# A change to a kernel

A Trainium2 kernel in raw Bass. Each change is traced through the code before it is run; then its result is given, and at the end why.

## The inputs

From the reference program:

~~~python
kernel_name = 'mk_cond_resid_d2_seqx_r4_60f772'
~~~

The reference program's inputs, by name, type and shape:

~~~text
x: float32 [4, 512, 512]
cond_2048: float32 [4, 512]
L0_cond_W_emb: float32 [512, 1024]
L0_cond_b_emb: float32 [1024]
L0_cond_g_norm: float32 [512]
L0_cond_W_qkv: float32 [512, 1536]
L0_cond_g_q: float32 [32]
L0_cond_g_k: float32 [32]
L0_cond_W_out: float32 [512, 512]
L1_cond_W_ih: float32 [512, 1536]
L1_cond_W_hh: float32 [512, 1536]
L1_cond_b_ih: float32 [1536]
L1_cond_b_hh: float32 [1536]
~~~

## The kernel

This version passes the check below. Parts that the changes do not touch are left out, as marked.

~~~python
from contextlib import ExitStack
import concourse.bass as bass
from concourse import mybir
ALU = mybir.AluOpType
ACT = mybir.ActivationFunctionType
F32 = mybir.dt.float32
AX_X = mybir.AxisListType.X
P = 128
B, T, D = 4, 512, 512
HEADS = 16
DH = D // HEADS
KT = D // P
TT = T // P
G = HEADS // 4
EPS = 1e-6
BLK = P // B
QD = 32
N_TILES = G * TT
N_QUADS = G * TT
LAG = 5
N_SLOTS = N_QUADS + LAG + 1
OUT_STEP = BLK - 1
def attention_gru_kernel(nc, x, cond, W_emb, b_emb, g_norm, W_qkv, g_q, g_k, W_out,
                         W_ih, W_hh, b_ih, b_hh, out):
    with ExitStack() as ctx:
        def sb(name, shape):
            return ctx.enter_context(nc.sbuf_tensor(name, shape, F32))
        def sem(name):
            return ctx.enter_context(nc.semaphore(name))
        wqkv = sb("wqkv", [P, KT, 3 * D])
        wout = sb("wout", [P, KT, D])
        wih = sb("wih", [P, KT, 3 * D])
        whh = sb("whh", [P, KT, 3 * D])
        ident = sb("ident", [P, P])
        gq_s = sb("gq_s", [P, 1])
        gk = sb("gk", [P, 1])
        condT = sb("condT", [P, KT, B])
        bembT = sb("bembT", [P, 2 * KT])
        gnT = sb("gnT", [P, KT])
# ... lines 40 to 42 left out
        brz2 = sb("brz2", [P, 2 * D])
        bhn = sb("bhn", [P, D])
        binT = sb("binT", [P, KT])
        half_neg = sb("half_neg", [P, 8])
        x1T = sb("x1T", [P, KT, B, T])
        wemb = x1T[:].rearrange("p k b t -> p (k b t)")[:, 0:KT * 2 * D].rearrange("p (k n) -> p k n", k=KT)
        xb = sb("xb", [P, TT, D])
        xr = sb("xr", [P, TT, D])
        xnT = sb("xnT", [P, KT, T])
        xT = sb("xT", [P, KT, T])
        ssq = sb("ssq", [P, TT])
        ms = sb("ms", [P, TT])
        rstd = sb("rstd", [P, TT])
        sq = sb("sq", [P, 2, 2 * P])
        qk_ss = sb("qk_ss", [P, 2, 8])
        qk_ms = sb("qk_ms", [P, 2, 8])
        qk_rs = sb("qk_rs", [P, 2, 8])
        qn = sb("qn", [P, 2, 2 * P])
        qkT = sb("qkT", [P, 2, 2, T])
        v_sb = sb("v_sb", [P, G, TT, P])
        probs = sb("probs", [P, 4, T])
        probsT = sb("probsT", [P, 4, TT, P])
        negmax = sb("negmax", [P, 2, 4])
        sums = sb("sums", [P, 2, 4])
        rexp = sb("rexp", [P, P])
        rT_sb = sb("rT_sb", [P, T])
        oT = sb("oT", [P, G, T])
        xr_flat = xr[:].rearrange("p a b -> p (a b)")
        xb_flat = xb[:].rearrange("p a b -> p (a b)")
# ... lines 72 to 88 left out
        ps = ctx.enter_context(nc.psum_tensor("ps", [P, 8, 512], F32))
        SC, PO, PJ, PM = (0, 1, 2, 3), 4, (5, 6), 7
        RQ, Z, RV, ZT, GR, GZ, GN, PH = range(8)
# ... lines 92 to 94 left out
        (ld_cond, ld_emb, ld_wqkv, ld_wout, ld_wih, ld_whh, ld_bias, ld_x, ld_g, st_out) = (
            sem(n) for n in ("ld_cond", "ld_emb", "ld_wqkv", "ld_wout", "ld_wih", "ld_whh", "ld_bias",
                             "ld_x", "ld_g", "st_out"))
        s = {n: sem(n) for n in (
            "ident_zero", "ident_ready", "half_ready", "emb_done", "bemb1", "mod_ready", "gq_ready",
            "ssq_done", "ms_done", "rstd_done", "modb_ready", "xr_ready", "xn_ps", "xnT_ready", "x_ps",
            "xT_ready", "out_sent", "pool_waited",
            "proj_done", "sq_done", "ss_done", "qkms_done", "qkrs_done", "qn_done", "tqk_done", "qkT_ready",
            "s_done", "max_done", "exp_done", "pt_done", "ptev_dve", "ptev_act",
            "rexp_done", "rtr_done", "r_ready", "pv_done", "oT_ready", "ox_ready", "y_done", "x1_ready",
            "brz_ready", "gi_const", "x1blk_ready", "gi_done", "gi_ready", "gin_ready", "inject_done",
# ... lines 106 to 112 left out
        def _(sp):
            nat = lambda w: w.rearrange("(k p) n -> p k n", p=P)
            for k in range(KT):
                sp.dma_start(condT[:, k, :], cond[:, P * k:P * k + P].rearrange("b p -> p b"),
                             allow_slow_non_contiguous=True).then_inc(ld_cond, 16)
            sp.dma_start(bembT[:], b_emb.rearrange("(k p) -> p k", p=P), allow_slow_non_contiguous=True).then_inc(ld_cond, 16)
            sp.dma_start(gnT[:], g_norm.rearrange("(k p) -> p k", p=P), allow_slow_non_contiguous=True).then_inc(ld_cond, 16)
            sp.dma_start(xb[:], x[0].rearrange("(t p) f -> p t f", p=P)).then_inc(ld_x, 16)
            sp.dma_start(wemb, nat(W_emb)).then_inc(ld_emb, 16)
            for hh in range(4):
                sp.dma_start(gq_s[QD * hh:QD * hh + QD, :], g_q.rearrange("(d o) -> d o", o=1)).then_inc(ld_g, 16)
                sp.dma_start(gk[QD * hh:QD * hh + QD, :], g_k.rearrange("(d o) -> d o", o=1)).then_inc(ld_g, 16)
            with sp.Fori(0, B - 1) as b:
                sp.wait_ge(s["xT_ready"], sp.snap(b * KT + KT))
                sp.dma_start(xb[:], x[bass.ds(b + 1, 1), :, :].rearrange("o (t p) f -> p (o t) f", p=P)).then_inc(ld_x, 16)
            with sp.Fori(0, T // BLK) as m:
                sp.wait_ge(s["outrow_ready"], sp.snap(m + 3))
                for b in range(B):
                    sp.dma_start(out[b, bass.ds(m * BLK, BLK), :], out_rows[BLK * b:BLK * b + BLK, :]).then_inc(st_out, 16)
                sp.wait_ge(st_out, sp.snap(m * (16 * B) + 16 * B))
                sp.sem_inc(s["out_sent"], 1)
            sp.wait_ge(st_out, 16 * B * T // BLK)
        @block.gpsimd
        def _(pool):
            def await_on_pool(semaphore, value):
                pool.wait_ge(semaphore, value)
                pool.sem_inc(s["pool_waited"], 1)
            pool.dma_start(wqkv[:], W_qkv.rearrange("(k p) n -> p k n", p=P)).then_inc(ld_wqkv, 16)
            nc.gpsimd.memset(ident[:], 0.0).then_inc(s["ident_zero"], 1)
            pool.wait_ge(s["ident_zero"], 1)
            nc.gpsimd.affine_select(out=ident[:], in_=ident[:], compare_op=ALU.not_equal, fill=1.0, base=0,
                                    pattern=[[-1, P]], channel_multiplier=1).then_inc(s["ident_ready"], 1)
            nc.gpsimd.memset(half_neg[:], -0.5).then_inc(s["half_ready"], 1)
            pool.dma_start(wout[:], W_out.rearrange("(k p) n -> p k n", p=P)).then_inc(ld_wout, 16)
            pool.dma_start(wih[:], W_ih.rearrange("(k p) n -> p k n", p=P)).then_inc(ld_wih, 16)
            pool.dma_start(whh[:], W_hh.rearrange("(k p) n -> p k n", p=P)).then_inc(ld_whh, 16)
            pool.dma_start(binT[:], b_ih[2 * D:3 * D].rearrange("(k p) -> p k", p=P),
                           allow_slow_non_contiguous=True).then_inc(ld_bias, 16)
            pool.dma_start(brz[:], b_ih[0:2 * D].partition_broadcast(P)).then_inc(ld_bias, 16)
            pool.dma_start(brz2[:], b_hh[0:2 * D].partition_broadcast(P)).then_inc(ld_bias, 16)
            pool.dma_start(bhn[:], b_hh[2 * D:3 * D].partition_broadcast(P)).then_inc(ld_bias, 16)
            pool.wait_ge(s["half_ready"], 1)
            with pool.Fori(0, B) as b:
                b1 = pool.snap(b + 1)
                await_on_pool(s["ssq_done"], b1)
                nc.gpsimd.tensor_scalar(ms[:], ssq[:], 1.0 / D, EPS, ALU.mult, ALU.add).then_inc(s["ms_done"], 1)
                await_on_pool(s["ms_done"], b1)
                nc.gpsimd.tensor_tensor(rstd[:], ms[:], half_neg[:, 0:TT], ALU.pow).then_inc(s["rstd_done"], 1)
                for n in range(N_TILES):
                    n1 = pool.snap(b * N_TILES + (n + 1))
                    await_on_pool(s["ss_done"], n1)
                    nc.gpsimd.tensor_scalar(qk_ms[:, n % 2], qk_ss[:, n % 2], 1.0 / DH, EPS, ALU.mult, ALU.add).then_inc(s["qkms_done"], 1)
                    await_on_pool(s["qkms_done"], n1)
                    nc.gpsimd.tensor_tensor(qk_rs[:, n % 2], qk_ms[:, n % 2], half_neg[:], ALU.pow).then_inc(s["qkrs_done"], 1)
                await_on_pool(s["oT_ready"], pool.snap(b * G + (G + 1)))
                await_on_pool(s["xT_ready"], pool.snap(b * KT + KT))
                nc.gpsimd.tensor_tensor(xT[:].rearrange("p k t -> p (k t)"), xT[:].rearrange("p k t -> p (k t)"),
                                        oT[:].rearrange("p k t -> p (k t)"), ALU.add).then_inc(s["ox_ready"], 1)
            def copy_x1(first):
                nc.gpsimd.tensor_copy(x1_blk.rearrange("p c (b t) -> p (c b) t", b=B),
                                      x1T[:].rearrange("p c b t -> p (c b) t")[:, :, bass.ds(first, BLK)]
                                      ).then_inc(s["x1blk_ready"], 1)
            await_on_pool(s["x1_ready"], (B + 1) * KT)
            copy_x1(0)
            await_on_pool(s["gi_done"], 1)
            copy_x1(BLK)
            with pool.Fori(0, T // BLK) as m:
                await_on_pool(s["gi_done"], pool.snap(m + 2))
                copy_x1((m + 2) % (T // BLK) * BLK)
                await_on_pool(s["outblk_done"], pool.snap(m * BLK + BLK))
                await_on_pool(s["outT_done"], pool.snap(m + 1))
                nc.gpsimd.tensor_copy(out_full, out_blk.rearrange("p u r -> p (u r)")).then_inc(s["outfull_ready"], 1)
        @block.tensor
        def _(pe):
            def transpose(dst, src):
                return nc.tensor.transpose(dst, src, ident[:])
# ... lines 189 to 191 left out
            for c in range(2 * KT):
                for k in range(KT):
                    last = nc.tensor.matmul(ps[:, PM, B * c:B * c + B], wemb[:, k, P * c:P * c + P], condT[:, k, :],
                                            start=(k == 0), stop=(k == KT - 1))
            last.then_inc(s["emb_done"], 1)
            pe.wait_ge(s["mod_ready"], 1)
            with pe.Fori(0, B) as b:
                for c in range(KT):
                    pe.wait_ge(s["x1_ready"], pe.snap(b * KT + (c + 1)))
                    for t in range(TT):
                        if c == 0:
                            pe.wait_ge(s["xr_ready"], pe.snap(b * TT + (t + 1)))
                        last = transpose(ps[:, SC[c], P * t:P * t + P], xr[:, t, P * c:P * c + P])
                    last.then_inc(s["xn_ps"], 1)
                for c in range(KT):
                    pe.wait_ge(s["xnT_ready"], pe.snap(b * KT + (c + 1)))
                    for t in range(TT):
                        last = transpose(ps[:, SC[c], P * t:P * t + P], xb[:, t, P * c:P * c + P])
                    last.then_inc(s["x_ps"], 1)
                pe.wait_ge(ld_wqkv, 16)
                for slot in range(N_SLOTS):
                    n, m = slot, slot - LAG
                    if 0 <= m < N_QUADS:
                        g, q = divmod(m, TT)
                        if q == 0:
                            pe.wait_ge(s["qkT_ready"], pe.snap(b * N_TILES + (TT * g + TT)))
                        for hh in range(4):
                            if m == 0:
                                pe.wait_ge(s["xT_ready"], pe.snap(b * KT + (hh + 1)))
                            elif hh < 2:
                                pe.wait_ge(s["ptev_dve"], pe.snap(b * (2 * N_QUADS) + (2 * m - 1 + hh)))
                            else:
                                pe.wait_ge(s["ptev_act"], pe.snap(b * (2 * N_QUADS) + (2 * m - 3 + hh)))
                            r = slice(QD * hh, QD * hh + QD)
                            nc.tensor.matmul(ps[:, SC[hh], :], qkT[r, g % 2, 0, P * q:P * q + P], qkT[r, g % 2, 1, :],
                                             start=True, stop=True, tile_position=(QD * hh, 0)).then_inc(s["s_done"], 1)
                    if 0 <= m - 1 < N_QUADS:
                        g, q = divmod(m - 1, TT)
                        u1 = b * N_QUADS + m
                        if q == 0:
                            pe.wait_ge(s["oT_ready"], pe.snap(b * G + (g + 1)))
                        pe.wait_ge(s["rexp_done"], pe.snap(u1))
                        pe.wait_ge(s["qkT_ready"], pe.snap(b * N_TILES + min(slot - 1, N_TILES)))
                        transpose(ps[:, PM, 0:P], rexp[:]).then_inc(s["rtr_done"], 1)
                        pe.wait_ge(s["ptev_dve"], pe.snap(b * (2 * N_QUADS) + 2 * m))
                        pe.wait_ge(s["ptev_act"], pe.snap(b * (2 * N_QUADS) + 2 * m))
                        for kc in range(TT):
                            for hh in range(4):
                                last = nc.tensor.matmul(
                                    ps[QD * hh:QD * hh + QD, PO, P * q:P * q + P],
                                    v_sb[:, g, kc, QD * hh:QD * hh + QD], probsT[:, hh, kc, :],
                                    start=(kc == 0), stop=(kc == TT - 1), tile_position=(0, QD * hh))
                        last.then_inc(s["pv_done"], 1)
                    if n < N_TILES:
                        g, t = divmod(n, TT)
                        if n == 0:
                            pe.wait_ge(s["xnT_ready"], pe.snap(b * KT + KT))
                        pe.wait_ge(s["qn_done"], pe.snap(b * N_TILES + (n + 1)))
                        for k in range(KT):
                            last = nc.tensor.matmul(ps[:, PJ[n % 2], 0:3 * P], xnT[:, k, P * t:P * t + P],
                                                    wqkv[:, k, :].rearrange("p (a g n) -> p a g n", a=3, g=G)[:, :, g, :],
                                                    start=(k == 0), stop=(k == KT - 1))
                        last.then_inc(s["proj_done"], 1)
                    if 1 <= n <= N_TILES:
                        pe.wait_ge(s["qn_done"], pe.snap(b * N_TILES + (n + 2)))
                        if n >= 2:
                            pe.wait_ge(s["qkT_ready"], pe.snap(b * N_TILES + (n - 1)))
                        if 0 <= m - 1:
                            pe.wait_ge(s["r_ready"], pe.snap(b * N_QUADS + m))
                        transpose(ps[:, PM, 0:P], qn[:, (n - 1) % 2, 0:P])
                        transpose(ps[:, PM, P:2 * P], qn[:, (n - 1) % 2, P:2 * P]).then_inc(s["tqk_done"], 1)
                    if 0 <= m < N_QUADS:
                        for hh in range(4):
                            pe.wait_ge(s["exp_done"], pe.snap(b * (4 * N_QUADS) + (4 * m + hh + 1)))
                            for kc in range(TT):
                                last = transpose(ps[:, SC[hh], P * kc:P * kc + P], probs[:, hh, P * kc:P * kc + P])
                            last.then_inc(s["pt_done"], 1)
                pe.wait_ge(ld_wout, 16)
                pe.wait_ge(s["oT_ready"], pe.snap(b * G + (G + 1)))
                for c in range(KT):
                    for k in range(KT):
                        last = nc.tensor.matmul(ps[:, SC[c], :], wout[:, k, P * c:P * c + P], oT[:, k, :],
                                                start=(k == 0), stop=(k == KT - 1))
                    last.then_inc(s["y_done"], 1)
            pe.wait_ge(ld_wih, 16)
            pe.wait_ge(ld_whh, 16)
            GI_PIECES = [(gate, c, k) for gate in range(3) for c in range(KT) for k in range(KT)]
            def gi_pieces(pieces):
                for gate, c, k in pieces:
                    cols = slice(D * gate + P * c, D * gate + P * c + P)
                    lhsT, rhs = (wih[:, k, cols], x1_blk[:, k, :]) if gate == 2 else (x1_blk[:, k, :], wih[:, k, cols])
                    last = nc.tensor.matmul(ps[:, (GR, GZ, GN)[gate], P * c:P * c + P], lhsT, rhs,
                                            start=(k == 0), stop=(k == KT - 1))
                return last
            def pieces_of(u):
                return GI_PIECES[len(GI_PIECES) * u // (BLK - 1):len(GI_PIECES) * (u + 1) // (BLK - 1)]
            def inject(bank, width, gates, u):
                for j in range(4):
                    last = nc.tensor.matmul(ps[QD * j:QD * j + B, bank, 0:width], ident[:, u::BLK], gate_cols(gi, gates, j),
                                            start=True, stop=False, tile_position=(0, QD * j))
                return last
            def add_hidden_side(bank, width, gates, prev):
                for k in range(KT):
                    for j in range(4):
                        last = nc.tensor.matmul(ps[QD * j:QD * j + B, bank, 0:width], prev[:, B * k:B * k + B],
                                                gate_cols(whh[:, k, :], gates, j), start=False, stop=(k == KT - 1),
                                                tile_position=(0, QD * j))
                return last
            R_AND_N, Z_ONLY = slice(0, 3, 2), 1
            def output_rows():
                for c in range(KT):
                    last = transpose(ps[:, PH, P * c:P * c + P], out_full[:, P * c:P * c + P])
                return last
# ... lines 305 to 312 left out
            with pe.Fori(0, T // BLK) as m:
                for u in range(BLK):
# ... lines 315 to 328 left out
                    if u == BLK - 2:
                        last.then_inc(s["gi_done"], 1)
                    pe.wait_ge(s["zT_done"], t2)
                    inject(Z, P, Z_ONLY, (u + 1) % BLK).then_inc(s["inject_done"], 1)
# ... lines 333 to 339 left out
        @block.scalar
        def _(act):
            act.wait_ge(ld_g, 128)
            nc.scalar.mul(gq_s[:], gq_s[:], DH ** -0.5).then_inc(s["gq_ready"], 1)
            with act.Fori(0, B) as b:
                b1 = act.snap(b + 1)
                act.wait_ge(ld_x, act.snap(b * 16 + 16))
                for t in range(TT):
                    last = nc.scalar.activation(probs[:, t, :], xb[:, t, :], ACT.Square, accum_out=ssq[:, t:t + 1])
                last.then_inc(s["ssq_done"], 1)
                for c in range(KT):
                    act.wait_ge(s["x_ps"], act.snap(b * KT + (c + 1)))
                    if c == 0:
                        act.wait_ge(s["x1_ready"], act.snap(b * KT + KT))
                    nc.scalar.activation(xT[:, c, :], ps[:, SC[c], :], ACT.Copy).then_inc(s["xT_ready"], 1)
                act.wait_ge(s["gq_ready"], 1)
                for slot in range(N_SLOTS):
                    n, m = slot, slot - LAG
                    if 0 <= m - 1 < N_QUADS:
                        g, q = divmod(m - 1, TT)
                        act.wait_ge(s["rtr_done"], act.snap(b * N_QUADS + m))
                        nc.scalar.activation(rT_sb[:, P * q:P * q + P], ps[:, PM, 0:P], ACT.Copy).then_inc(s["r_ready"], 1)
                    if 0 <= m < N_QUADS:
                        for hh in range(4):
                            act.wait_ge(s["max_done"], act.snap(b * (4 * N_QUADS) + (4 * m + hh + 1)))
                            nc.scalar.activation(probs[:, hh, :], ps[:, SC[hh], :], ACT.Exp,
                                                 bias=negmax[:, m % 2, hh:hh + 1],
                                                 accum_out=sums[:, m % 2, hh:hh + 1]).then_inc(s["exp_done"], 1)
                    if n < N_TILES:
                        g, t = divmod(n, TT)
                        act.wait_ge(s["proj_done"], act.snap(b * N_TILES + (n + 1)))
                        nc.scalar.activation(v_sb[:, g, t, :], ps[:, PJ[n % 2], 2 * P:3 * P], ACT.Copy)
                        nc.scalar.activation(sq[:, n % 2, :], ps[:, PJ[n % 2], 0:2 * P], ACT.Square).then_inc(s["sq_done"], 1)
                    if 1 <= n <= N_TILES:
                        g, t = divmod(n - 1, TT)
                        act.wait_ge(s["tqk_done"], act.snap(b * N_TILES + n))
                        nc.scalar.activation(qkT[:, g % 2, 0, P * t:P * t + P], ps[:, PM, 0:P], ACT.Copy, scale=gq_s[:])
                        nc.scalar.activation(qkT[:, g % 2, 1, P * t:P * t + P], ps[:, PM, P:2 * P], ACT.Copy,
                                             scale=gk[:]).then_inc(s["qkT_ready"], 1)
                    if 0 <= m < N_QUADS:
                        for hh in (2, 3):
                            act.wait_ge(s["pt_done"], act.snap(b * (4 * N_QUADS) + (4 * m + hh + 1)))
                            nc.scalar.activation(probsT[:, hh, :, :].rearrange("p k q -> p (k q)"), ps[:, SC[hh], :],
                                                 ACT.Copy).then_inc(s["ptev_act"], 1)
            act.wait_ge(ld_bias, 16 * 4)
            def evacuate_gi_n():
                for c in range(KT):
                    last = nc.scalar.activation(gi_nT[:, :, B * c:B * c + B].rearrange("p t b -> p b t"),
                                                ps[:, GN, P * c:P * c + P].rearrange("p (b t) -> p b t", b=B),
                                                ACT.Identity, bias=binT[:, c:c + 1])
                return last
            def evacuate_rows():
                return nc.scalar.activation(out_rows, ps[:, PH, :], ACT.Copy)
            act.wait_ge(s["gi_done"], 1)
            evacuate_gi_n().then_inc(s["gin_ready"], 1)
            with act.Fori(0, T // BLK) as m:
                for u in range(BLK):
# ... lines 397 to 399 left out
                    nc.scalar.activation(b4(t_r[:]), from_block(rT_ps), ACT.Tanh, scale=0.5).then_inc(s["tr_done"], 1)
                    act.wait_ge(s["v_done"], t1)
                    nc.scalar.activation(n_new[:], v_ps, ACT.Tanh).then_inc(s["n_done"], 1)
                    act.wait_ge(s["zT_done"], t2)
                    nc.scalar.activation(b4(t_z[:]), from_block(zT_ps), ACT.Tanh, scale=0.5).then_inc(s["tz_done"], 1)
                act.wait_ge(s["gi_done"], act.snap(m + 2))
                evacuate_gi_n().then_inc(s["gin_ready"], 1)
                act.wait_ge(s["outT_done"], act.snap(m + 1))
                act.wait_ge(s["out_sent"], act.snap(m + 1))
                evacuate_rows().then_inc(s["outrow_ready"], 1)
            act.wait_ge(s["outT_done"], T // BLK + 1)
            act.wait_ge(s["out_sent"], T // BLK + 1)
            evacuate_rows().then_inc(s["outrow_ready"], 1)
        @block.vector
        def _(dve):
            prime = (("x1_ready", KT), ("qn_done", 2), ("oT_ready", 1), ("outrow_ready", 1), ("out_sent", 2))
            for name, count in prime:
                dve.sem_inc(s[name], count)
            dve.wait_ge(ld_cond, 16 * (KT + 2))
            nc.vector.tensor_scalar_add(bembT[:, 0:KT], bembT[:, 0:KT], 1.0).then_inc(s["bemb1"], 1)
            dve.wait_ge(s["emb_done"], 1)
            dve.wait_ge(s["bemb1"], 1)
            for c in range(KT):
                nc.vector.tensor_scalar(mod_all[:, :, c], ps[:, PM, B * c:B * c + B], bembT[:, c:c + 1], gnT[:, c:c + 1],
                                        ALU.add, ALU.mult)
                last = nc.vector.tensor_scalar(mod_all[:, :, KT + c], ps[:, PM, B * (KT + c):B * (KT + c) + B],
                                               bembT[:, KT + c:KT + c + 1], None, ALU.add)
            last.then_inc(s["mod_ready"], 1)
            dve.wait_ge(s["mod_ready"], 1)
            with dve.Fori(0, B) as b:
                nc.vector.tensor_copy(mod_b[:].rearrange("p (o n) -> p o n", o=1),
                                      mod_all[:, bass.ds(b, 1), :]).then_inc(s["modb_ready"], 1)
                dve.wait_ge(s["rstd_done"], dve.snap(b + 1))
                for t in range(TT):
                    nc.vector.tensor_scalar(xr[:, t, :], xb[:, t, :], rstd[:, t:t + 1], None, ALU.mult).then_inc(s["xr_ready"], 1)
                dve.wait_ge(s["modb_ready"], dve.snap(b + 1))
                for c in range(KT):
                    dve.wait_ge(s["xn_ps"], dve.snap(b * KT + (c + 1)))
                    nc.vector.tensor_scalar(xnT[:, c, :], ps[:, SC[c], :], mod_b[:, c:c + 1], mod_b[:, KT + c:KT + c + 1],
                                            ALU.mult, ALU.add).then_inc(s["xnT_ready"], 1)
                for slot in range(N_SLOTS):
                    n, m = slot, slot - LAG
                    if 0 <= m < N_QUADS:
                        for hh in range(4):
                            dve.wait_ge(s["s_done"], dve.snap(b * (4 * N_QUADS) + (4 * m + hh + 1)))
                            nc.vector.reduce_max(negmax[:, m % 2, hh:hh + 1], ps[:, SC[hh], :], AX_X,
                                                 negate=True).then_inc(s["max_done"], 1)
                    if 1 <= n <= N_TILES:
                        i = n - 1
                        dve.wait_ge(s["qkrs_done"], dve.snap(b * N_TILES + n))
                        nc.vector.tensor_tensor(
                            qn[:, i % 2, :].rearrange("p (h d) -> p h d", d=DH),
                            ps[:, PJ[i % 2], 0:2 * P].rearrange("p (h d) -> p h d", d=DH),
                            qk_rs[:, i % 2, :].unsqueeze(2).broadcast_to([P, 8, DH]), ALU.mult).then_inc(s["qn_done"], 1)
                    if 0 <= m - 1 < N_QUADS and (m - 1) % TT == TT - 1:
                        dve.wait_ge(s["pv_done"], dve.snap(b * N_QUADS + m))
                        dve.wait_ge(s["r_ready"], dve.snap(b * N_QUADS + m))
                        nc.vector.tensor_tensor(oT[:, (m - 1) // TT, :], ps[:, PO, :], rT_sb[:], ALU.mult).then_inc(s["oT_ready"], 1)
                    if 0 <= m < N_QUADS:
                        dve.wait_ge(s["exp_done"], dve.snap(b * (4 * N_QUADS) + (4 * m + 4)))
                        if m > 0:
                            dve.wait_ge(s["rtr_done"], dve.snap(b * N_QUADS + m))
                        nc.vector.reciprocal(rexp[:].rearrange("p (h d) -> p h d", d=DH),
                                             sums[:, m % 2, :].unsqueeze(2).broadcast_to([P, 4, DH])).then_inc(s["rexp_done"], 1)
                        for hh in (0, 1):
                            dve.wait_ge(s["pt_done"], dve.snap(b * (4 * N_QUADS) + (4 * m + hh + 1)))
                            nc.vector.tensor_copy(probsT[:, hh, :, :].rearrange("p k q -> p (k q)"),
                                                  ps[:, SC[hh], :]).then_inc(s["ptev_dve"], 1)
                    if n < N_TILES:
                        dve.wait_ge(s["sq_done"], dve.snap(b * N_TILES + (n + 1)))
                        nc.vector.reduce_sum(qk_ss[:, n % 2, :], sq[:, n % 2, :].rearrange("p (h d) -> p h d", d=DH),
                                             AX_X).then_inc(s["ss_done"], 1)
                dve.wait_ge(s["ox_ready"], dve.snap(b + 1))
                for c in range(KT):
                    dve.wait_ge(s["y_done"], dve.snap(b * KT + (c + 1)))
                    nc.vector.tensor_tensor(x1T[:, c, bass.ds(b, 1), :], ps[:, SC[c]:SC[c] + 1, :], xT[:, c:c + 1, :],
                                            ALU.add).then_inc(s["x1_ready"], 1)
            dve.wait_ge(s["x1_ready"], (B + 1) * KT)
            dve.wait_ge(ld_bias, 16 * 4)
            nc.vector.tensor_tensor(brz[:], brz[:], brz2[:], ALU.add).then_inc(s["brz_ready"], 1)
            nc.vector.tensor_copy(gi[:, 2 * D:3 * D], bhn[:]).then_inc(s["gi_const"], 1)
            nc.vector.memset(ps[:, RQ, :], 0.0).then_inc(s["qT_done"], 1)
# ... lines 482 to 484 left out
            dve.wait_ge(s["brz_ready"], 1)
            def evacuate_gi_rz():
                nc.vector.tensor_tensor(gi[:, 0:D], ps[:, GR, :], brz[:, 0:D], ALU.add)
                return nc.vector.tensor_tensor(gi[:, D:2 * D], ps[:, GZ, :], brz[:, D:2 * D], ALU.add)
# ... lines 489 to 531 left out
_INS = ["x", "cond_2048", "L0_cond_W_emb", "L0_cond_b_emb", "L0_cond_g_norm", "L0_cond_W_qkv", "L0_cond_g_q",
        "L0_cond_g_k", "L0_cond_W_out", "L1_cond_W_ih", "L1_cond_W_hh", "L1_cond_b_ih", "L1_cond_b_hh"]
def kernel(**inputs):
# ... lines 535 to 540 left out
    for name in _INS:
        a = _np.ascontiguousarray(inputs[name])
        arrays[f"in_{name}"] = a
        args.append(nc.dram_tensor(f"in_{name}", a.shape, _mybir.dt.from_np(a.dtype), kind="ExternalInput").ap())
    args.append(nc.dram_tensor("out_0", (B, T, D), F32, kind="ExternalOutput").ap())
# ... lines 546 to 549 left out
~~~

## The check

Each version is built for the chip and then run in the instruction-level simulator with its race detector on. The run must end, and the outputs must be finite and agree with the reference within bounds. A version can fail by a data race, a semaphore race, a deadlock, NaN or inf, wrong values, a read of memory that it has not written, or a refusal by the build. The simulator fills memory that was never written with NaN and refuses most reads of bytes that still belong to an earlier tile.

## Change 1, to the kernel above

~~~diff
--- before.py
+++ after.py
@@ -17,7 +17,7 @@
 QD = 32
 N_TILES = G * TT
 N_QUADS = G * TT
-LAG = 5
+LAG = 6
 N_SLOTS = N_QUADS + LAG + 1
 OUT_STEP = BLK - 1
 def attention_gru_kernel(nc, x, cond, W_emb, b_emb, g_norm, W_qkv, g_q, g_k, W_out,
@@ -32,8 +32,8 @@
         wih = sb("wih", [P, KT, 3 * D])
         whh = sb("whh", [P, KT, 3 * D])
         ident = sb("ident", [P, P])
-        gq_s = sb("gq_s", [P, 1])
-        gk = sb("gk", [P, 1])
+        gq = sb("gq", [P, 1])
+        gk_s = sb("gk_s", [P, 1])
         condT = sb("condT", [P, KT, B])
         bembT = sb("bembT", [P, 2 * KT])
         gnT = sb("gnT", [P, KT])
@@ -43,7 +43,6 @@
         brz2 = sb("brz2", [P, 2 * D])
         bhn = sb("bhn", [P, D])
         binT = sb("binT", [P, KT])
-        half_neg = sb("half_neg", [P, 8])
         x1T = sb("x1T", [P, KT, B, T])
         wemb = x1T[:].rearrange("p k b t -> p (k b t)")[:, 0:KT * 2 * D].rearrange("p (k n) -> p k n", k=KT)
         xb = sb("xb", [P, TT, D])
@@ -52,6 +51,7 @@
         xT = sb("xT", [P, KT, T])
         ssq = sb("ssq", [P, TT])
         ms = sb("ms", [P, TT])
+        half_neg = sb("half_neg", [P, 8])
         rstd = sb("rstd", [P, TT])
         sq = sb("sq", [P, 2, 2 * P])
         qk_ss = sb("qk_ss", [P, 2, 8])
@@ -64,8 +64,9 @@
         probsT = sb("probsT", [P, 4, TT, P])
         negmax = sb("negmax", [P, 2, 4])
         sums = sb("sums", [P, 2, 4])
+        recip = sb("recip", [P, 4])
         rexp = sb("rexp", [P, P])
-        rT_sb = sb("rT_sb", [P, T])
+        rT_sb = sb("rT_sb", [P, 2, T])
         oT = sb("oT", [P, G, T])
         xr_flat = xr[:].rearrange("p a b -> p (a b)")
         xb_flat = xb[:].rearrange("p a b -> p (a b)")
@@ -96,10 +97,10 @@
             sem(n) for n in ("ld_cond", "ld_emb", "ld_wqkv", "ld_wout", "ld_wih", "ld_whh", "ld_bias",
                              "ld_x", "ld_g", "st_out"))
         s = {n: sem(n) for n in (
-            "ident_zero", "ident_ready", "half_ready", "emb_done", "bemb1", "mod_ready", "gq_ready",
-            "ssq_done", "ms_done", "rstd_done", "modb_ready", "xr_ready", "xn_ps", "xnT_ready", "x_ps",
+            "ident_zero", "ident_ready", "emb_done", "bemb1", "gn_ready", "mod_ready", "gk_ready",
+            "ssq_done", "rstd_done", "modb_ready", "xr_ready", "xn_ps", "xnT_ready", "x_ps",
             "xT_ready", "out_sent", "pool_waited",
-            "proj_done", "sq_done", "ss_done", "qkms_done", "qkrs_done", "qn_done", "tqk_done", "qkT_ready",
+            "proj_done", "sq_done", "ss_done", "recip_done", "half_ready", "ms_done", "qkms_done", "qkrs_done", "qn_done", "tqk_done", "qkT_ready",
             "s_done", "max_done", "exp_done", "pt_done", "ptev_dve", "ptev_act",
             "rexp_done", "rtr_done", "r_ready", "pv_done", "oT_ready", "ox_ready", "y_done", "x1_ready",
             "brz_ready", "gi_const", "x1blk_ready", "gi_done", "gi_ready", "gin_ready", "inject_done",
@@ -120,8 +121,8 @@
             sp.dma_start(xb[:], x[0].rearrange("(t p) f -> p t f", p=P)).then_inc(ld_x, 16)
             sp.dma_start(wemb, nat(W_emb)).then_inc(ld_emb, 16)
             for hh in range(4):
-                sp.dma_start(gq_s[QD * hh:QD * hh + QD, :], g_q.rearrange("(d o) -> d o", o=1)).then_inc(ld_g, 16)
-                sp.dma_start(gk[QD * hh:QD * hh + QD, :], g_k.rearrange("(d o) -> d o", o=1)).then_inc(ld_g, 16)
+                sp.dma_start(gq[QD * hh:QD * hh + QD, :], g_q.rearrange("(d o) -> d o", o=1)).then_inc(ld_g, 16)
+                sp.dma_start(gk_s[QD * hh:QD * hh + QD, :], g_k.rearrange("(d o) -> d o", o=1)).then_inc(ld_g, 16)
             with sp.Fori(0, B - 1) as b:
                 sp.wait_ge(s["xT_ready"], sp.snap(b * KT + KT))
                 sp.dma_start(xb[:], x[bass.ds(b + 1, 1), :, :].rearrange("o (t p) f -> p (o t) f", p=P)).then_inc(ld_x, 16)
@@ -155,13 +156,13 @@
             with pool.Fori(0, B) as b:
                 b1 = pool.snap(b + 1)
                 await_on_pool(s["ssq_done"], b1)
-                nc.gpsimd.tensor_scalar(ms[:], ssq[:], 1.0 / D, EPS, ALU.mult, ALU.add).then_inc(s["ms_done"], 1)
+                nc.gpsimd.tensor_scalar(ms[:], ssq[:], D * EPS, None, ALU.add).then_inc(s["ms_done"], 1)
                 await_on_pool(s["ms_done"], b1)
                 nc.gpsimd.tensor_tensor(rstd[:], ms[:], half_neg[:, 0:TT], ALU.pow).then_inc(s["rstd_done"], 1)
                 for n in range(N_TILES):
                     n1 = pool.snap(b * N_TILES + (n + 1))
                     await_on_pool(s["ss_done"], n1)
-                    nc.gpsimd.tensor_scalar(qk_ms[:, n % 2], qk_ss[:, n % 2], 1.0 / DH, EPS, ALU.mult, ALU.add).then_inc(s["qkms_done"], 1)
+                    nc.gpsimd.tensor_scalar(qk_ms[:, n % 2], qk_ss[:, n % 2], DH * EPS, None, ALU.add).then_inc(s["qkms_done"], 1)
                     await_on_pool(s["qkms_done"], n1)
                     nc.gpsimd.tensor_tensor(qk_rs[:, n % 2], qk_ms[:, n % 2], half_neg[:], ALU.pow).then_inc(s["qkrs_done"], 1)
                 await_on_pool(s["oT_ready"], pool.snap(b * G + (G + 1)))
@@ -210,7 +211,19 @@
                     last.then_inc(s["x_ps"], 1)
                 pe.wait_ge(ld_wqkv, 16)
                 for slot in range(N_SLOTS):
-                    n, m = slot, slot - LAG
+                    n, i, m = slot, slot - 2, slot - LAG
+                    if 0 <= m - 1 < N_QUADS or 0 <= i < N_TILES:
+                        if 0 <= m - 2:
+                            pe.wait_ge(s["r_ready"], pe.snap(b * N_QUADS + (m - 1)))
+                        if 1 <= i:
+                            pe.wait_ge(s["qkT_ready"], pe.snap(b * N_TILES + min(i, N_TILES)))
+                    if 0 <= m - 1 < N_QUADS:
+                        pe.wait_ge(s["rexp_done"], pe.snap(b * N_QUADS + m))
+                        transpose(ps[:, PM, 2 * P:3 * P], rexp[:]).then_inc(s["rtr_done"], 1)
+                    if 0 <= i < N_TILES:
+                        pe.wait_ge(s["qn_done"], pe.snap(b * N_TILES + (i + 3)))
+                        transpose(ps[:, PM, 0:P], qn[:, i % 2, 0:P])
+                        transpose(ps[:, PM, P:2 * P], qn[:, i % 2, P:2 * P]).then_inc(s["tqk_done"], 1)
                     if 0 <= m < N_QUADS:
                         g, q = divmod(m, TT)
                         if q == 0:
@@ -227,12 +240,8 @@
                                              start=True, stop=True, tile_position=(QD * hh, 0)).then_inc(s["s_done"], 1)
                     if 0 <= m - 1 < N_QUADS:
                         g, q = divmod(m - 1, TT)
-                        u1 = b * N_QUADS + m
                         if q == 0:
                             pe.wait_ge(s["oT_ready"], pe.snap(b * G + (g + 1)))
-                        pe.wait_ge(s["rexp_done"], pe.snap(u1))
-                        pe.wait_ge(s["qkT_ready"], pe.snap(b * N_TILES + min(slot - 1, N_TILES)))
-                        transpose(ps[:, PM, 0:P], rexp[:]).then_inc(s["rtr_done"], 1)
                         pe.wait_ge(s["ptev_dve"], pe.snap(b * (2 * N_QUADS) + 2 * m))
                         pe.wait_ge(s["ptev_act"], pe.snap(b * (2 * N_QUADS) + 2 * m))
                         for kc in range(TT):
@@ -242,30 +251,27 @@
                                     v_sb[:, g, kc, QD * hh:QD * hh + QD], probsT[:, hh, kc, :],
                                     start=(kc == 0), stop=(kc == TT - 1), tile_position=(0, QD * hh))
                         last.then_inc(s["pv_done"], 1)
+                    def project(k):
+                        g, t = divmod(n, TT)
+                        return nc.tensor.matmul(ps[:, PJ[n % 2], 0:3 * P], xnT[:, k, P * t:P * t + P],
+                                                wqkv[:, k, :].rearrange("p (a g n) -> p a g n", a=3, g=G)[:, :, g, :],
+                                                start=(k == 0), stop=(k == KT - 1))
                     if n < N_TILES:
-                        g, t = divmod(n, TT)
                         if n == 0:
                             pe.wait_ge(s["xnT_ready"], pe.snap(b * KT + KT))
                         pe.wait_ge(s["qn_done"], pe.snap(b * N_TILES + (n + 1)))
-                        for k in range(KT):
-                            last = nc.tensor.matmul(ps[:, PJ[n % 2], 0:3 * P], xnT[:, k, P * t:P * t + P],
-                                                    wqkv[:, k, :].rearrange("p (a g n) -> p a g n", a=3, g=G)[:, :, g, :],
-                                                    start=(k == 0), stop=(k == KT - 1))
-                        last.then_inc(s["proj_done"], 1)
-                    if 1 <= n <= N_TILES:
-                        pe.wait_ge(s["qn_done"], pe.snap(b * N_TILES + (n + 2)))
-                        if n >= 2:
-                            pe.wait_ge(s["qkT_ready"], pe.snap(b * N_TILES + (n - 1)))
-                        if 0 <= m - 1:
-                            pe.wait_ge(s["r_ready"], pe.snap(b * N_QUADS + m))
-                        transpose(ps[:, PM, 0:P], qn[:, (n - 1) % 2, 0:P])
-                        transpose(ps[:, PM, P:2 * P], qn[:, (n - 1) % 2, P:2 * P]).then_inc(s["tqk_done"], 1)
-                    if 0 <= m < N_QUADS:
-                        for hh in range(4):
+                        project(0)
+                    for hh in range(4):
+                        if 0 <= m < N_QUADS:
                             pe.wait_ge(s["exp_done"], pe.snap(b * (4 * N_QUADS) + (4 * m + hh + 1)))
                             for kc in range(TT):
                                 last = transpose(ps[:, SC[hh], P * kc:P * kc + P], probs[:, hh, P * kc:P * kc + P])
                             last.then_inc(s["pt_done"], 1)
+                        if n < N_TILES and hh == 1:
+                            project(1)
+                    if n < N_TILES:
+                        project(2)
+                        project(3).then_inc(s["proj_done"], 1)
                 pe.wait_ge(ld_wout, 16)
                 pe.wait_ge(s["oT_ready"], pe.snap(b * G + (G + 1)))
                 for c in range(KT):
@@ -340,7 +346,7 @@
         @block.scalar
         def _(act):
             act.wait_ge(ld_g, 128)
-            nc.scalar.mul(gq_s[:], gq_s[:], DH ** -0.5).then_inc(s["gq_ready"], 1)
+            nc.scalar.mul(gk_s[:], gk_s[:], DH ** 0.5).then_inc(s["gk_ready"], 1)
             with act.Fori(0, B) as b:
                 b1 = act.snap(b + 1)
                 act.wait_ge(ld_x, act.snap(b * 16 + 16))
@@ -352,31 +358,31 @@
                     if c == 0:
                         act.wait_ge(s["x1_ready"], act.snap(b * KT + KT))
                     nc.scalar.activation(xT[:, c, :], ps[:, SC[c], :], ACT.Copy).then_inc(s["xT_ready"], 1)
-                act.wait_ge(s["gq_ready"], 1)
+                act.wait_ge(s["gk_ready"], 1)
                 for slot in range(N_SLOTS):
-                    n, m = slot, slot - LAG
+                    j, i, m = slot - 1, slot - 2, slot - LAG
+                    if 0 <= j < N_TILES:
+                        g, t = divmod(j, TT)
+                        act.wait_ge(s["proj_done"], act.snap(b * N_TILES + (j + 1)))
+                        nc.scalar.activation(v_sb[:, g, t, :], ps[:, PJ[j % 2], 2 * P:3 * P], ACT.Copy)
+                        nc.scalar.activation(sq[:, j % 2, :], ps[:, PJ[j % 2], 0:2 * P], ACT.Square).then_inc(s["sq_done"], 1)
+                    if 0 <= i < N_TILES:
+                        act.wait_ge(s["tqk_done"], act.snap(b * N_TILES + (i + 1)))
                     if 0 <= m - 1 < N_QUADS:
                         g, q = divmod(m - 1, TT)
                         act.wait_ge(s["rtr_done"], act.snap(b * N_QUADS + m))
-                        nc.scalar.activation(rT_sb[:, P * q:P * q + P], ps[:, PM, 0:P], ACT.Copy).then_inc(s["r_ready"], 1)
+                        nc.scalar.activation(rT_sb[:, g % 2, P * q:P * q + P], ps[:, PM, 2 * P:3 * P], ACT.Copy).then_inc(s["r_ready"], 1)
+                    if 0 <= i < N_TILES:
+                        g, t = divmod(i, TT)
+                        nc.scalar.activation(qkT[:, g % 2, 0, P * t:P * t + P], ps[:, PM, 0:P], ACT.Copy, scale=gq[:])
+                        nc.scalar.activation(qkT[:, g % 2, 1, P * t:P * t + P], ps[:, PM, P:2 * P], ACT.Copy,
+                                             scale=gk_s[:]).then_inc(s["qkT_ready"], 1)
                     if 0 <= m < N_QUADS:
                         for hh in range(4):
                             act.wait_ge(s["max_done"], act.snap(b * (4 * N_QUADS) + (4 * m + hh + 1)))
                             nc.scalar.activation(probs[:, hh, :], ps[:, SC[hh], :], ACT.Exp,
                                                  bias=negmax[:, m % 2, hh:hh + 1],
                                                  accum_out=sums[:, m % 2, hh:hh + 1]).then_inc(s["exp_done"], 1)
-                    if n < N_TILES:
-                        g, t = divmod(n, TT)
-                        act.wait_ge(s["proj_done"], act.snap(b * N_TILES + (n + 1)))
-                        nc.scalar.activation(v_sb[:, g, t, :], ps[:, PJ[n % 2], 2 * P:3 * P], ACT.Copy)
-                        nc.scalar.activation(sq[:, n % 2, :], ps[:, PJ[n % 2], 0:2 * P], ACT.Square).then_inc(s["sq_done"], 1)
-                    if 1 <= n <= N_TILES:
-                        g, t = divmod(n - 1, TT)
-                        act.wait_ge(s["tqk_done"], act.snap(b * N_TILES + n))
-                        nc.scalar.activation(qkT[:, g % 2, 0, P * t:P * t + P], ps[:, PM, 0:P], ACT.Copy, scale=gq_s[:])
-                        nc.scalar.activation(qkT[:, g % 2, 1, P * t:P * t + P], ps[:, PM, P:2 * P], ACT.Copy,
-                                             scale=gk[:]).then_inc(s["qkT_ready"], 1)
-                    if 0 <= m < N_QUADS:
                         for hh in (2, 3):
                             act.wait_ge(s["pt_done"], act.snap(b * (4 * N_QUADS) + (4 * m + hh + 1)))
                             nc.scalar.activation(probsT[:, hh, :, :].rearrange("p k q -> p (k q)"), ps[:, SC[hh], :],
@@ -417,8 +423,10 @@
                 dve.sem_inc(s[name], count)
             dve.wait_ge(ld_cond, 16 * (KT + 2))
             nc.vector.tensor_scalar_add(bembT[:, 0:KT], bembT[:, 0:KT], 1.0).then_inc(s["bemb1"], 1)
+            nc.vector.tensor_scalar_mul(gnT[:], gnT[:], D ** 0.5).then_inc(s["gn_ready"], 1)
             dve.wait_ge(s["emb_done"], 1)
             dve.wait_ge(s["bemb1"], 1)
+            dve.wait_ge(s["gn_ready"], 1)
             for c in range(KT):
                 nc.vector.tensor_scalar(mod_all[:, :, c], ps[:, PM, B * c:B * c + B], bembT[:, c:c + 1], gnT[:, c:c + 1],
                                         ALU.add, ALU.mult)
@@ -438,37 +446,38 @@
                     nc.vector.tensor_scalar(xnT[:, c, :], ps[:, SC[c], :], mod_b[:, c:c + 1], mod_b[:, KT + c:KT + c + 1],
                                             ALU.mult, ALU.add).then_inc(s["xnT_ready"], 1)
                 for slot in range(N_SLOTS):
-                    n, m = slot, slot - LAG
+                    j, m = slot - 1, slot - LAG
+                    if 0 <= j < N_TILES:
+                        dve.wait_ge(s["sq_done"], dve.snap(b * N_TILES + (j + 1)))
+                        nc.vector.reduce_sum(qk_ss[:, j % 2, :], sq[:, j % 2, :].rearrange("p (h d) -> p h d", d=DH),
+                                             AX_X).then_inc(s["ss_done"], 1)
                     if 0 <= m < N_QUADS:
                         for hh in range(4):
                             dve.wait_ge(s["s_done"], dve.snap(b * (4 * N_QUADS) + (4 * m + hh + 1)))
                             nc.vector.reduce_max(negmax[:, m % 2, hh:hh + 1], ps[:, SC[hh], :], AX_X,
                                                  negate=True).then_inc(s["max_done"], 1)
-                    if 1 <= n <= N_TILES:
-                        i = n - 1
-                        dve.wait_ge(s["qkrs_done"], dve.snap(b * N_TILES + n))
-                        nc.vector.tensor_tensor(
-                            qn[:, i % 2, :].rearrange("p (h d) -> p h d", d=DH),
-                            ps[:, PJ[i % 2], 0:2 * P].rearrange("p (h d) -> p h d", d=DH),
-                            qk_rs[:, i % 2, :].unsqueeze(2).broadcast_to([P, 8, DH]), ALU.mult).then_inc(s["qn_done"], 1)
-                    if 0 <= m - 1 < N_QUADS and (m - 1) % TT == TT - 1:
-                        dve.wait_ge(s["pv_done"], dve.snap(b * N_QUADS + m))
-                        dve.wait_ge(s["r_ready"], dve.snap(b * N_QUADS + m))
-                        nc.vector.tensor_tensor(oT[:, (m - 1) // TT, :], ps[:, PO, :], rT_sb[:], ALU.mult).then_inc(s["oT_ready"], 1)
-                    if 0 <= m < N_QUADS:
-                        dve.wait_ge(s["exp_done"], dve.snap(b * (4 * N_QUADS) + (4 * m + 4)))
-                        if m > 0:
-                            dve.wait_ge(s["rtr_done"], dve.snap(b * N_QUADS + m))
-                        nc.vector.reciprocal(rexp[:].rearrange("p (h d) -> p h d", d=DH),
-                                             sums[:, m % 2, :].unsqueeze(2).broadcast_to([P, 4, DH])).then_inc(s["rexp_done"], 1)
                         for hh in (0, 1):
                             dve.wait_ge(s["pt_done"], dve.snap(b * (4 * N_QUADS) + (4 * m + hh + 1)))
                             nc.vector.tensor_copy(probsT[:, hh, :, :].rearrange("p k q -> p (k q)"),
                                                   ps[:, SC[hh], :]).then_inc(s["ptev_dve"], 1)
-                    if n < N_TILES:
-                        dve.wait_ge(s["sq_done"], dve.snap(b * N_TILES + (n + 1)))
-                        nc.vector.reduce_sum(qk_ss[:, n % 2, :], sq[:, n % 2, :].rearrange("p (h d) -> p h d", d=DH),
-                                             AX_X).then_inc(s["ss_done"], 1)
+                        dve.wait_ge(s["exp_done"], dve.snap(b * (4 * N_QUADS) + (4 * m + 4)))
+                        nc.vector.reciprocal(recip[:], sums[:, m % 2, :]).then_inc(s["recip_done"], 1)
+                    if 0 <= j < N_TILES:
+                        dve.wait_ge(s["qkrs_done"], dve.snap(b * N_TILES + (j + 1)))
+                        nc.vector.tensor_tensor(
+                            qn[:, j % 2, :].rearrange("p (h d) -> p h d", d=DH),
+                            ps[:, PJ[j % 2], 0:2 * P].rearrange("p (h d) -> p h d", d=DH),
+                            qk_rs[:, j % 2, :].unsqueeze(2).broadcast_to([P, 8, DH]), ALU.mult).then_inc(s["qn_done"], 1)
+                    if 0 <= m < N_QUADS:
+                        dve.wait_ge(s["recip_done"], dve.snap(b * N_QUADS + (m + 1)))
+                        if m > 0:
+                            dve.wait_ge(s["rtr_done"], dve.snap(b * N_QUADS + m))
+                        nc.vector.tensor_copy(rexp[:].rearrange("p (h d) -> p h d", d=DH),
+                                              recip[:].unsqueeze(2).broadcast_to([P, 4, DH])).then_inc(s["rexp_done"], 1)
+                    if 0 <= m - 1 < N_QUADS and (m - 1) % TT == TT - 1:
+                        dve.wait_ge(s["pv_done"], dve.snap(b * N_QUADS + m))
+                        dve.wait_ge(s["r_ready"], dve.snap(b * N_QUADS + m))
+                        nc.vector.tensor_tensor(oT[:, (m - 1) // TT, :], ps[:, PO, :], rT_sb[:, (m - 1) // TT % 2, :], ALU.mult).then_inc(s["oT_ready"], 1)
                 dve.wait_ge(s["ox_ready"], dve.snap(b + 1))
                 for c in range(KT):
                     dve.wait_ge(s["y_done"], dve.snap(b * KT + (c + 1)))
~~~

### Trace

1. Hunks in order.
 - `LAG` 5→6, so `N_SLOTS` = 16+6+1 = 23.
 - `gq_s`/`gk` become `gq`/`gk_s`, loads included; the scale moves to `gk_s` with factor DH**0.5.
 - `half_neg` moves in the allocation order; `recip` [P,4] is added; `rT_sb` grows to [P,2,T].
 - Semaphores: `gq_ready` goes; `gn_ready`, `gk_ready`, `recip_done` are new.
 - Pool: the mean becomes sum + D*EPS, or sum + DH*EPS.
 - PE: the slot body is reordered, with the rexp transpose in `PM` columns 256..383, the qk transposes at slot n+2, and projection split by `project(k)`.
 - ACT: `proj` work at slot j=n+1, qk evacuation at i=n+2, rT double-buffered.
 - DVE: `gnT` scaled by D**0.5; the slot body is reordered; reciprocal is split into `recip` and a broadcast copy.

2. Scaling. Before: rstd = (ssq/D+EPS)^-0.5 = D^0.5·(ssq+D·EPS)^-0.5. `gnT` takes the D^0.5, and mod_all's first half is (emb+bemb+1)*gnT, so xnT is unchanged. For q and k each loses DH^0.5; the product loses DH, while the old scale was DH^-0.5. New factor on gk: DH·DH^-0.5 = DH^0.5. This matches.

3. Names. Does anything printed still read `gq_s`, `gk` or `gq_ready`? The ACT scales are `gq[:]` and `gk_s[:]`, and the wait is on `gk_ready`. `act.wait_ge(ld_g, 128)` covers 8 loads of 16 before `gk_s` is scaled. ACT reads `gk_s` after `gk_ready`. Nothing printed is stale; lines 72 to 88 are unseen.

4. `gnT` scaling: loaded under `ld_cond` 16*(KT+2)=96, and the SP queue posts 4+1+1=6 loads there. DVE waits 96, scales, then waits `gn_ready` 1 before reading. Ordered. Pool ops `tensor_scalar(..., D*EPS, None, ALU.add)` use the form already used on DVE with None; `half_neg` is waited by `half_ready`.

5. Prime values: `qn_done` starts at 2, `x1_ready` at 4, `oT_ready` at 1. These sem_incs come before the waits. `qn_done` after batch b tile i is 2+16b+i+1.

6. PE transposes of qn at slot i+2: wait `qn_done` ≥ 16b+i+3, i.e. tile i's qn done. Projection n waits 16b+n+1: tile n−2's qn done (2+16b+n−2+1 = 16b+n+1). So `PJ[n%2]` has its qn read finished; are the ACT reads of that bank finished too? qn(n−2) follows `qkrs_done`, from `ss_done`, from `sq_done`, which is on the Square after the v copy on the same FIFO engine. The v copy's completion ahead of Square rests on ACT's in-order completion, as in the earlier arrangement: both ran in that order before as well, so this pair is unmodified. Strict FIFO is what the Trainium skill (PSUM page) states for ScalarE.

7. Does the steady state deadlock? Slot n, with m<0, say slot 2: PE transposes qn tile 0, needing DVE at slot 1 (j=0): `sq_done` 1, from ACT slot 1 after `proj_done` 1, from PE slot 0. Fine. Then PE projects tile 2. ACT slot 2: j=1 waits `proj_done` 2 (PE slot 1), which was reached; then `tqk_done` 1 (PE slot 2), then evacuates. DVE slot 2: `sq_done` 2. PE slot 3: waits `qkT_ready` min(1,16)=1 (ACT slot 2), then qn tile 1 (DVE slot 2). No cycle.

8. Slots with m=0: slot 6. PE top: i=4, waits `qkT_ready` 4 (ACT slot 5, tile 3), transposes tile 4. Then scores m=0: q==0 waits `qkT_ready` b*16+4 = 4, meaning tiles 0..3. Satisfied at once. Then project tile 6 k=0, waiting `qn_done` 7 → tile 4, done. Transposes of probs wait `exp_done`, from ACT slot 6: j=5 `proj_done` 6 (PE slot 5); `tqk_done` 5 (PE slot 6 top); then exp waiting `max_done`. DVE slot 6: `sq_done` 6 (ACT slot 6 start), reduce_sum, then reduce_max on `s_done`, then ptev on `pt_done` 1,2, then `exp_done`, recip, then qn for tile 5, then rexp. PE: hh=0,1 probs transposes, project(1), hh=2,3, project(2), project(3). ACT hh 2,3 evacuate. Fine.

9. Slot 7, m=1: PE top: `m-2`=-1 so no r wait; `1<=i` waits `qkT_ready` 5 (ACT slot 6, done before exps). `rexp_done` 1: DVE slot 6. Transpose to PM columns 256..383, `rtr_done` 1. Then qn tile 5 with `qn_done` 8 = DVE slot 6. ACT slot 7: j=6, `tqk_done` 6, `rtr_done` 1, rT copy. Slot 8: r wait `m-1`=1, `r_ready` 1. PM bank: PE transposes wait both ACT readers of the previous slot, so PE and ACT do not touch PM together: ACT waits `tqk_done` before the rT copy, and the tqk transposes follow the rexp transpose. After tiles end (i≥16, slot ≥18), ACT waits only `rtr_done`, with PE issuing no tqk then. At i=16 the guard: slot 18, m=12, waits `r_ready` 11 and `qkT_ready` min(16,16)=16. Good.

10. The `transpose` wrapper's flags on one bank: transposes are single writes, so none of them accumulates in `PM`.

11. Last slots: slot 22, m=16, m−1=15. PE: `r_ready` 15, `rexp_done` 16 (DVE slot 21), transpose, PV of m=15. DVE slot 22: m−1=15, pv 16, `r_ready` 16, oT group 3. j=21 is out of range. Good. `oT_ready` at batch end: 1+4b+4.

12. PV: q==0 waits `oT_ready` b*4+g+1. At g=1, m−1=4, slot 11: needs oT group 0 done, i.e. DVE slot 10 (m−1=3), at the end of the DVE slot. DVE slot 10 needs `pv_done` 4 (PE slot 10) and `r_ready` 4 (ACT slot 10). PE slot 11 issues scores before PV; DVE slot 10 does not depend on slot 11. Fine.

13. `v_sb` for PV: PV of group g at m−1=4g, slot 4g+7, reads `v_sb[:, g, 0..3]`, written by ACT at slots j+1 up to 4g+4. What orders them for PE? `qkT_ready` ≥ 4g+4 at scores q==0 (slot 4g+6), whose evacuation of tile 4g+3 runs at ACT slot 4g+5, after the v copy. FIFO order plus the chain `sq_done` →…→ `qn_done` also covers it.

14. `qkT[g%2]` reuse: group g+2's tile 0, tile 4g+8, is evacuated at ACT slot 4g+10. Group g scores run m=4g..4g+3, PE slots 4g+6..4g+9. Is ACT at slot 4g+10 ordered after scores of slot 4g+9? ACT's exp at slot 4g+9 waited `max_done`, itself after `s_done` of that quad, all four heads. Ordered. For old LAG=5, scores ended at slot 4g+8 and evacuation was at n=4g+9. With the two-slot delay, LAG=6 exactly holds. First reads: tile 4g+3 is evacuated at slot 4g+5, scores at 4g+6. Fine.

15. `probsT` reuse: PE score m waits ptev of m−1 for PSUM; ACT/DVE write `probsT` for m after PV(m−1) has read? Scores m (slot s), then PV m−1 (slot s), then the probs transposes of slot s with `pt_done`, all on PE, so `pt_done` follows PV in program order and matmuls complete in order. Good. But the ptev waits in scores: hh<2 wait dve 2m−1+hh = 2(m−1)+1+hh; act 2m−3+hh for hh=2 is 2m−1. Good. PV waits 2m: both.

16. `probs` reuse: ACT exp m writes `probs[hh]` after `max_done` of m, after `s_done` of m; PE order puts transposes of m−1 earlier. Good. Batch-start Square into `probs[:, t]`: batch b+1 on ACT starts when? After ACT slot 22 of batch b; transposes of m=15 were in slot 21, with ACT waiting `pt_done` for hh 2,3 and PE in order. Good.

17. DVE order within a slot: ptev now precedes recip. `negmax`, `sums` double-buffered by m%2: exp m+2 writes `sums[m%2]` after max(m+2), later than recip(m) on DVE. Is recip(m) complete at that point? `recip_done` is waited by DVE itself before rexp. Good. `negmax[m%2]` write at m+2: exp(m) done, since DVE waited `exp_done` 4m+4. Good.

18. `recip` overwrite at m+1: the rexp copy of m read it; DVE waits `rexp_done`? Not itself, but recip(m+1) follows many waits: max for m+1… does any depend on `rexp_done` m+1? `pt_done` of m+1: PE's slot for m+1 waits `rexp_done` at its top (m−1+1), before scores. So `s_done` implies it. Good. `rexp` rewrite waits `rtr_done` m; across batches, m=0 has no wait, yet batch b's r was consumed long before via oT and x1.

19. `rT_sb[:, g%2]` overwrite: group g+2's first write at slot 4g+8+7; oT of g is at DVE slot 4g+10. ACT slot 4g+15 waits `rtr_done` 4g+9, after PE PV in slot 4g+11 that waited `oT_ready`. Ordered. Batch crossing: closes through `x1_ready`. But with old single buffering PE waited in an ordered fashion; now the rexp transpose precedes PV's `oT_ready` wait, which is why two buffers exist: group g+1's first write goes to the other half.

20. DVE oT reads PO and PE's next PV waits `oT_ready`: same as step 12. PO last group vs next batch: batch b+1 g=0 waits (b+1)*4+1. Good.

21. PJ bank conflict: PE projects tile n in slot n into `PJ[n%2]`; ACT reads tile n−1's, DVE too: the other bank. In bank n%2, ACT reads v and Square at slot n+1, DVE qn then waits on `qkrs_done`. Serial. The `proj_done` is on project(3) alone.

22. An accumulation group now spans transposes in other banks SC; zero regions are per bank, so `PJ` bits are untouched by SC clears. The SC transposes read `probs`, 128x128 full; interleaving weights is fine, each matmul carrying its own operand.

23. `xnT` rewrites in the next batch and the projection: `xnT_ready` n==0 wait remains. DVE's xnT write waits `xn_ps`, which PE does after the batch. Fine. `sq[j%2]` overwrite: ACT Square(j) after `proj_done` j+1, after `qn_done` of j−2, after ss. Good. `qk_ss[j%2]` overwrite by DVE at j: Pool read of j−2 done as qn(j−2) waited `qkrs_done`. `qn[j%2]` overwrite by qn(j): PE read of tile j−2 must be done. qn(j) on DVE at slot j+1; tile j−2's transpose is at PE slot j top. Chain: `qkrs_done` j+1 ← `proj_done` j+1 ← PE slot j, after the transposes. Good.

24. Pool's `qk_ms` overwrite is on the same engine as the pow that reads it; the awaited `qkms_done` covers only the write before that pow. `qk_ms[n%2]` at n vs pow read n−2: `ss_done` n+1 follows proj n, which follows qn(n−2). Good.

25. Batch boundary in PM: batch b+1's first qn transposes (slot 2, i=0) have no wait on `qkT_ready` or `r_ready`. Batch b's last ACT read of PM is r(15), which oT group 3 waited, then `oT_ready` before y. Ordered. DVE's mod reads of PM are closed by `mod_ready`. SC first use: m==0 waits `xT_ready`.

26. `wait_ge` exactness: `recip_done`, `gn_ready` and `gk_ready` each have one incrementer. `r_ready` and `tqk_done` likewise. `oT_ready` and `qn_done` have prime incs on DVE, their own engine.

27. Space: rT_sb adds 2048 bytes, recip 16. Summing printed: wqkv, wih, whh 24576 each = 73728; wout 8192; ident 512; brz2 4096; bhn 2048; x1T 32768; xb, xr, xnT, xT 32768; sq and qn 4096; qkT 8192; v_sb 8192; probs 8192; probsT 8192; rexp 512; rT_sb 4096; oT 8192. Total 203776; brz (2D, unseen line) about 4096 gives 207872. Small ones: condT 64, bembT 32, gnT 16, others about 300. mod_all [.,B,8] about 128, mod_b 32. That is about 208500 printed against ≈208 KiB = 212992, leaving about 4.4 KB. Lines 40 to 42 hold only three declarations (mod_all, mod_b, brz plausibly); lines 72 to 88 perhaps contain views of `xr_flat` and `xb_flat` and small tiles such as t_r, n_new, t_z. `gi` at 6144 would not fit as new space beside the old total of about 206400, unless it is a view. Old slack about 6.5 KB; growth 2064. The total cannot be completed, and the growth may be absorbed.

28. Forecast: every ordering traced closes, with slot arithmetic matching `LAG` 6. The riskiest new access is the PM sharing of columns 256..383 with the qk transposes, closed by ACT's `tqk_done` wait before the rT copy and PE's top-of-slot `r_ready`/`qkT_ready` waits. The residual risk is space in the unseen lines. A pass is expected.

Verdict before the run: it passes the check (chance of passing: 80 in 100).

### Result

The version passed the check.

## Why change 1 passed

A near version failed with a data race:

~~~text
RaceCondition: Single-core race (core 0)
WRITE(rT_sb) without proper synchronization with prior op READ(rT_sb) which is DVE instruction #80, but this WRITE is only synchronized with DVE instructions through #79.
Prior Instruction I-4267 : DVE TensorTensor wait:S[r_ready]>=R[DVE_tmp_4097] out=[dt.float32@oT_set:[[2048, 128], [1, 512]]] in=[dt.float32@ps_set+2048:[[4096, 128], [1, 512]], dt.float32@rT_sb_set:[[512, 128], [1, 512]]] op=AluOpType.mult  update:S[oT_ready]++1
[cut]
~~~

From that version to this one:

~~~diff
--- before.py
+++ after.py
@@ -67,5 +67,5 @@
         recip = sb("recip", [P, 4])
         rexp = sb("rexp", [P, P])
-        rT_sb = sb("rT_sb", [P, T])
+        rT_sb = sb("rT_sb", [P, 2, T])
         oT = sb("oT", [P, G, T])
         xr_flat = xr[:].rearrange("p a b -> p (a b)")
@@ -372,5 +372,5 @@
                         g, q = divmod(m - 1, TT)
                         act.wait_ge(s["rtr_done"], act.snap(b * N_QUADS + m))
-                        nc.scalar.activation(rT_sb[:, P * q:P * q + P], ps[:, PM, 2 * P:3 * P], ACT.Copy).then_inc(s["r_ready"], 1)
+                        nc.scalar.activation(rT_sb[:, g % 2, P * q:P * q + P], ps[:, PM, 2 * P:3 * P], ACT.Copy).then_inc(s["r_ready"], 1)
                     if 0 <= i < N_TILES:
                         g, t = divmod(i, TT)
@@ -478,5 +478,5 @@
                         dve.wait_ge(s["pv_done"], dve.snap(b * N_QUADS + m))
                         dve.wait_ge(s["r_ready"], dve.snap(b * N_QUADS + m))
-                        nc.vector.tensor_tensor(oT[:, (m - 1) // TT, :], ps[:, PO, :], rT_sb[:], ALU.mult).then_inc(s["oT_ready"], 1)
+                        nc.vector.tensor_tensor(oT[:, (m - 1) // TT, :], ps[:, PO, :], rT_sb[:, (m - 1) // TT % 2, :], ALU.mult).then_inc(s["oT_ready"], 1)
                 dve.wait_ge(s["ox_ready"], dve.snap(b + 1))
                 for c in range(KT):
~~~

The place most easily broken is the reuse of `rT_sb`. In DVE slot 4g+10, the `rexp` copy for quad m=4g+4 now comes before the `oT` multiply of group g, which reads `rT_sb`. That copy's `rexp_done` releases PE's transpose at the top of slot 4g+11, ahead of PE's `oT_ready` wait. `rtr_done` then releases ACT's first write for group g+1, which nothing orders after the multiply.

With one [P, T] buffer this is the near version's race. The message's prior read #80 is the `oT` TensorTensor waiting on `r_ready`, and the `rT_sb` write is ordered only through DVE #79, likely that `rexp` copy.

In the passing kernel before the change, PE waited on `oT_ready` before the `rexp` transpose.

Here `rT_sb[:, g % 2, P * q:P * q + P]` sends group g+1 to the other half. Group g's half is rewritten at slot 4g+15. By then PE has passed slot 4g+11's `pe.wait_ge(s["oT_ready"], pe.snap(b * G + (g + 1)))`; for the reading group g its value is 4b+g+2, reached only after group g's multiply. The rule is the message's: a write must be ordered after earlier reads of those bytes.

On a chip. No chip run of this version is shown, and a pass in the simulator leaves that open.

The trace in hindsight. The forecast was right. Step 19 decided it: it found the other half for group g+1, the slot 4g+15 rewrite and the `oT_ready` wait in slot 4g+11.

Step 27 has a false claim: "`gi` at 6144 would not fit as new space beside the old total of about 206400". 206400+6144 is 212544, below about 212,800. It is the new total, about 208500+6144=214644, that would exceed the limit. The printed sum of 203776 recounts correctly.

Step 27 rested on left-out declarations, and step 3 on unseen lines 72 to 88. The pass settles that the build finds space and that no stale name remains. Step 4's Pool operand form with None rested on a DVE line; the pass shows that the build accepts it.

To carry over. When a reorder moves a producer's transpose ahead of the wait that guarded a single buffer, recompute which semaphore still orders the buffer's next write after its last read. If a second half replaces that wait, check that the wait is passed before the first half is rewritten.
